# A change to a kernel

A Trainium2 kernel in Tile for eight cores. Each change is traced through the code before it is run; then its result is given, and at the end why.

## The inputs

From the reference program:

~~~python
kernel_name = 'mk_conv_preact_d2_conv_nchw256_r4_8675ad'
~~~

The reference program's inputs, by name, type and shape, before any split over the cores:

~~~text
x: bfloat16 [32, 64, 56, 56]
L0_conv_weight: bfloat16 [64, 64, 3, 3]
L0_conv_scale: bfloat16 [64]
L1_conv_v_reduce: bfloat16 [16, 64]
L1_conv_g_reduce: bfloat16 [16]
L1_conv_b_reduce: bfloat16 [16]
L1_conv_bn_gamma: bfloat16 [16]
L1_conv_bn_beta: bfloat16 [16]
L1_conv_bn_mean: bfloat16 [16]
L1_conv_bn_var: bfloat16 [16]
L1_conv_v_span: bfloat16 [784, 16]
L1_conv_g_span: bfloat16 [784]
L1_conv_b_span: bfloat16 [784]
~~~

## The kernel

This version passes the check below.

~~~python
import contextlib
import numpy as np
import ml_dtypes
from concourse import bass, mybir
from concourse.libnrt import PhysicalAddress, logical_to_physical_core_id, get_dma_mask_from_physical
BF = mybir.dt.bfloat16
F32 = mybir.dt.float32
AF = mybir.ActivationFunctionType
OP = mybir.AluOpType
E = mybir.EngineType
NP = 119
NQ = 117
NPC = 19
CHUNKS = [(0, 0, 1), (0, 1, 2), (0, 3, 3), (0, 6, 2), (1, 0, 3), (1, 3, 3), (1, 6, 1), (1, 7, 1)]
MAXR = 3
EPS = 1e-5
def input_shard_spec():
    return {"x": (("core_a", "core_b", "hbm"), None, None, None)}
def kernel(tc, ins, outs):
    nc = tc.nc
    out = outs[0]
    x = ins["x"]
    ident_d = nc.inline_tensor(np.eye(128, dtype=np.float32).astype(ml_dtypes.bfloat16), name="c_ident")
    pa = np.zeros((128, 128), np.float32)
    pb = np.zeros((128, 2, 128), np.float32)
    for i in range(128):
        for j in range(128):
            if i // 2 == j // 2:
                pa[i, j] = 0.5
            if (i % 64) // 2 == (j % 64) // 2:
                pb[i, j // 64, j] = 0.25
    pair_d = nc.inline_tensor(np.concatenate([pa, pb.reshape(128, 256)], axis=1), name="c_pair")
    e17 = np.zeros((17, NP), np.float32)
    mk = np.zeros((NP, 7), np.float32)
    for f in range(7):
        for j in range(17):
            e17[j, f * 17 + j] = 1.0
            mk[f * 17 + j, 6 - f] = 1.0
    e17_d = nc.inline_tensor(e17, name="c_e17")
    mk_d = nc.inline_tensor(mk, name="c_mask")
    Wp = nc.dram_tensor("wp_tab", [11, 16, 19 * 17], BF)
    Xd = [nc.dram_tensor(f"xpatch{P}", [3, 1241, 128], BF) for P in range(2)]
    recv = [nc.dram_tensor(f"recv{k}", [7, 128, 392 * n], BF) for k, (P, r0, n) in enumerate(CHUNKS)]
    with contextlib.ExitStack() as st:
        cpool = st.enter_context(tc.tile_pool(name="const", bufs=1))
        xpool = st.enter_context(tc.tile_pool(name="xp", bufs=1))
        wk = st.enter_context(tc.tile_pool(name="wk", bufs=2))
        xtp = st.enter_context(tc.tile_pool(name="xt", bufs=2))
        up = st.enter_context(tc.tile_pool(name="u", bufs=3))
        ps8 = st.enter_context(tc.psum_pool(name="ps8", bufs=1))
        rot = [0, 0]
        def banks2():
            j = (rot[0] + 1) // 2 % 3
            rot[0] = 2 * ((rot[0] + 1) // 2) + 2
            return ps8.tile([128, 2, 512], F32, name=f"pair{j}", offset=4096 * j)
        def bank_of6(dt=F32):
            j = rot[0] % 6
            rot[0] += 1
            return ps8.tile([128, 2048 // mybir.dt.size(dt)], dt, name=f"one{j}_{mybir.dt.size(dt)}", offset=2048 * j)
        def bank_small():
            j = 6 + rot[1] % 2
            rot[1] += 1
            return ps8.tile([128, 512], F32, name=f"small{j}", offset=2048 * j)
        xin = [xpool.tile([128, 56, 56], BF, name=f"xin{P}") for P in range(2)]
        def load_x(P):
            for h in range(2):
                nc.sync.dma_start(out=xin[P][:, 28 * h:28 * h + 28, :].rearrange("p h w -> p (h w)"),
                                  in_=x[2 * P:2 * P + 2, :, 28 * h:28 * h + 28, :].rearrange("b c h w -> (b c) (h w)"))
        load_x(0)
        csc = cpool.tile([64, 1], BF, name="csc")
        nc.scalar.dma_start(out=csc[:], in_=ins["L0_conv_scale"][:].rearrange("(p o) -> p o", o=1))
        ident = cpool.tile([128, 128], BF, name="ident")
        nc.scalar.dma_start(out=ident[:], in_=ident_d[:])
        cw = cpool.tile([64, 64, 9], BF, name="cw")
        nc.scalar.dma_start(out=cw[:], in_=ins["L0_conv_weight"][:].rearrange("o i kh kw -> o i (kh kw)"))
        pair = cpool.tile([128, 384], F32, name="pair")
        nc.scalar.dma_start(out=pair[:, :128], in_=pair_d[:, :128])
        epst = cpool.tile([128, 2], F32, name="epst")
        nc.vector.memset(epst[:, 0:1], EPS)
        nc.scalar.activation(out=epst[:, 1:2], in_=epst[:, 0:1], func=AF.Sqrt)
        vs = cpool.tile([112, 7, 16], BF, name="vs")
        load_x(1)
        nc.sync.dma_start(out=vs[:], in_=ins["L1_conv_v_span"][:].rearrange("(ki q) j -> q ki j", ki=7))
        gs = cpool.tile([112, 7], BF, name="gs")
        nc.sync.dma_start(out=gs[:], in_=ins["L1_conv_g_span"][:].rearrange("(ki q) -> q ki", ki=7), allow_slow_non_contiguous=True)
        bs = cpool.tile([112, 7], BF, name="bs")
        nc.sync.dma_start(out=bs[:], in_=ins["L1_conv_b_span"][:].rearrange("(ki q) -> q ki", ki=7), allow_slow_non_contiguous=True)
        vr = cpool.tile([16, 64], BF, name="vr")
        nc.sync.dma_start(out=vr[:], in_=ins["L1_conv_v_reduce"][:])
        sm = cpool.tile([16, 6], BF, name="sm")
        for i, n in enumerate(("g_reduce", "b_reduce", "bn_gamma", "bn_beta", "bn_mean", "bn_var")):
            nc.sync.dma_start(out=sm[:, i:i + 1], in_=ins["L1_conv_" + n][:].rearrange("(p o) -> p o", o=1))
        e17t = cpool.tile([17, NP], F32, name="e17t")
        nc.sync.dma_start(out=e17t[:], in_=e17_d[:])
        mask = cpool.tile([NP, 7], F32, name="mask")
        nc.sync.dma_start(out=mask[:], in_=mk_d[:])
        nc.sync.dma_start(out=pair[:, 128:], in_=pair_d[:, 128:])
        xs = [[xpool.tile([128, 30, 58], BF, name=f"xs{P}{h}") for h in range(2)] for P in range(2)]
        x1f = [xpool.tile([128, 3600], BF, name=f"x1n{P}") for P in range(2)]
        x1n = [t[:, :3360].rearrange("p (h w) -> p h w", w=60) for t in x1f]
        x1 = [xpool.tile([128, 56, 56], BF, name=f"x1_{P}") for P in range(2)]
        for P in range(2):
            for h in range(2):
                nc.gpsimd.memset(xs[P][h][:, 29 * h:29 * h + 1, :], 0.0)
                nc.gpsimd.memset(xs[P][h][:, :, 0:58:57], 0.0)
        zt = cpool.tile([128, 384], BF, name="zt")
        nc.gpsimd.memset(zt[:], 0.0)
        for P in range(2):
            nc.gpsimd.memset(x1n[P][:, :, 56:60], 0.0)
            nc.gpsimd.memset(x1f[P][:, 3360:], 0.0)
        zv = zt[:].rearrange("p (w c) -> p w c", w=3)
        nc.gpsimd.dma_start(out=Wp[0:2].rearrange("k g f -> (k g) f"), in_=zt[:32, :323])
        nc.gpsimd.dma_start(out=Wp[9:11].rearrange("k g f -> (k g) f"), in_=zt[:32, :323])
        for P in range(2):
            nc.gpsimd.dma_start(out=Xd[P][:, 0:61, :].rearrange("w r c -> r w c"), in_=zv[:61])
            nc.gpsimd.dma_start(out=Xd[P][:, 1181:1241, :].rearrange("w r c -> r w c"), in_=zv[:60])
        sgw = cpool.tile([64, 9, 2, 64], BF, name="sgw")
        dsc = cpool.tile([64, 64], BF, name="dsc")
        wc = cpool.tile([128, 9, 64], BF, name="wc")
        def conv_weights_a():
            for h in range(2):
                nc.scalar.activation(out=sgw[:, :, h, :], in_=cw[:].rearrange("o i k -> o k i"), func=AF.Sign)
            nc.vector.tensor_tensor(out=dsc[:], in0=ident[:64, :64], in1=csc[:, 0:1].to_broadcast([64, 64]), op=OP.mult)
        def conv_weights_b():
            ptw = banks2()
            for k in range(9):
                nc.tensor.matmul(ptw[:, k // 8, (k % 8) * 64:(k % 8) * 64 + 64], lhsT=sgw[:, k, :, :].rearrange("o h i -> o (h i)"),
                                 rhs=dsc[:], start=True, stop=True)
            nc.vector.tensor_copy(out=wc[:].rearrange("p k o -> p (k o)"), in_=ptw[:].rearrange("p a b -> p (a b)")[:, :576])
        R = {}
        load = [0.0, 0.0]
        sums = [cpool.tile([128, 2], F32, name=f"sums{P}") for P in range(2)]
        negm = [cpool.tile([128, 1], F32, name=f"negm{P}") for P in range(2)]
        def mean(P):
            for h in range(2):
                nc.vector.tensor_scalar(out=x1[P][:, 28 * h:28 * h + 28, :], in0=xin[P][:, 28 * h:28 * h + 28, :], scalar1=1.0, scalar2=0.0,
                                        op0=OP.mult, op1=OP.add, accum_out=sums[P][:, h:h + 1])
        def mean_pair(P):
            pm = bank_small()
            for h in range(2):
                nc.tensor.matmul(pm[:, :1], lhsT=pair[:, 0:128], rhs=sums[P][:, h:h + 1], start=(h == 0), stop=(h == 1))
            nc.vector.tensor_scalar(out=negm[P][:], in0=pm[:, :1], scalar1=-1.0 / 3136.0, scalar2=None, op0=OP.mult)
        def sign(P, h):
            for (o0, o1, r0) in (((1, 29, 0), (29, 30, 28)) if h == 0 else ((0, 29, 27),)):
                nc.scalar.activation(out=xs[P][h][:, o0:o1, 1:57], in_=xin[P][:, r0:r0 + o1 - o0, :], func=AF.Sign,
                                     bias=negm[P][:, :1], scale=1.0)
        stats = {}
        def conv(P, c):
            if c == 0:
                stats[P] = wk.tile([128, 2, 4, 6], F32, name="stats")
            h, l0 = c // 2, 14 * (c % 2)
            pc = [bank_of6() for _ in range(2)]
            for k in range(10):
                for b in range(2):
                    for s_ in range(2):
                        if k < 9:
                            kh, kw = k // 3, k % 3
                            lhsT = wc[64 * b:64 * b + 64, k, :]
                            rhs = xs[P][h][64 * b:64 * b + 64, l0 + 7 * s_ + kh:l0 + 7 * s_ + kh + 7, kw:kw + 56]
                        else:
                            lhsT = ident[64 * b:64 * b + 64, 64 * b:64 * b + 64]
                            rhs = xin[P][64 * b:64 * b + 64, 14 * c + 7 * s_:14 * c + 7 * s_ + 7, :]
                        nc.tensor.matmul(pc[b][64 * s_:64 * s_ + 64, :392], lhsT=lhsT, rhs=rhs, start=(k == 0), stop=(k == 9))
                yield
            for b in range(2):
                for s_ in range(2):
                    dst = x1[P][64 * b:64 * b + 64, 14 * c + 7 * s_:14 * c + 7 * s_ + 7, :].rearrange("p h w -> p (h w)")
                    src = pc[b][64 * s_:64 * s_ + 64, :392]
                    if b == 1 and s_ == 1:
                        nc.vector.tensor_copy(out=dst, in_=src)
                    else:
                        nc.scalar.copy(out=dst, in_=src)
                nc.vector.bn_stats(out=stats[P][:, b, c, :], in_=pc[b][:, :392])
        def normalize(P):
            mv = wk.tile([128, 2, 2], F32, name="mv")
            for b in range(2):
                nc.vector.bn_aggr(out=mv[:, b, :], in_=stats[P][:, b].rearrange("p a b -> p (a b)"))
            msq = wk.tile([128, 2], F32, name="msq")
            nc.vector.tensor_tensor(out=msq[:], in0=mv[:, :, 0], in1=mv[:, :, 0], op=OP.mult)
            nc.vector.tensor_tensor(out=mv[:, :, 1], in0=mv[:, :, 1], in1=msq[:], op=OP.add)
            yield
            pm = bank_small()
            for b in range(2):
                nc.tensor.matmul(pm[:, :2], lhsT=pair[:, 128 + 128 * b:256 + 128 * b], rhs=mv[:, b, :], start=(b == 0), stop=(b == 1))
            g = wk.tile([128, 5], F32, name="g5")
            nc.vector.tensor_copy(out=g[:, 0:2], in_=pm[:, :2])
            nc.vector.scalar_tensor_tensor(out=g[:, 2:3], in0=g[:, 0:1], scalar=g[:, 0:1], in1=g[:, 1:2], op0=OP.mult, op1=OP.subtract)
            yield
            nc.scalar.activation(out=g[:, 2:3], in_=g[:, 2:3], func=AF.Sqrt, scale=-1.0, bias=epst[:, 0:1])
            yield
            nc.vector.reciprocal(out=g[:, 3:4], in_=g[:, 2:3])
            nc.vector.scalar_tensor_tensor(out=g[:, 4:5], in0=g[:, 0:1], scalar=-1.0, in1=g[:, 3:4], op0=OP.mult, op1=OP.mult)
            for h in range(2):
                (nc.vector if P == 0 else nc.gpsimd).tensor_scalar(out=x1n[P][:, 28 * h:28 * h + 28, 0:56], in0=x1[P][:, 28 * h:28 * h + 28, :],
                                        scalar1=g[:, 3:4], scalar2=g[:, 4:5], op0=OP.mult, op1=OP.add)
            yield
        def transposes(P, h):
            xts = wk.tile([112, 3, 5, 128], BF, name="xts")
            for b in range(3):
                pt = bank_of6(BF)[:].rearrange("p (k c) -> p k c", c=128)
                for k in range(5):
                    o = 1680 * h + 3 * k + b
                    nc.tensor.transpose(pt[:, k, :], x1f[P][:, o:o + 15 * 127 + 1:15], ident[:])
                src = pt[:112, :5, :].rearrange("p k c -> p (k c)")
                dst = xts[:, b].rearrange("p k c -> p (k c)")
                yield
                nc.vector.tensor_copy(out=dst, in_=src)
                load[1] += 400
                nc.sync.dma_start(out=Xd[P][b, 61 + 560 * h:621 + 560 * h, :].rearrange("(p k) c -> p (k c)", k=5), in_=dst)
        def rmaps(P):
            pr = [bank_of6() for _ in range(2)]
            xr = x1n[P].rearrange("p (r f) (a t) -> p f t r a", f=7, t=3)
            for tt in range(3):
                for f in range(7):
                    for b in range(2):
                        nc.tensor.matmul(pr[b][:, 152 * tt:152 * tt + 152].rearrange("p (r a) -> p r a", a=NPC),
                                         lhsT=WR[64 * b:64 * b + 64, 17 * f:17 * f + 128],
                                         rhs=xr[64 * b:64 * b + 64, f, 2 - tt, :, 0:NPC], start=(f == 0), stop=(f == 6),
                                         skip_group_check=True)
            yield
            r = wk.tile([NP, 2, 456], BF, name="r", bufs=1)
            for b in range(2):
                nc.scalar.activation(out=r[:, b], in_=pr[b][:NP, :456], func=AF.Relu, bias=stv[:, 1:2], scale=stv[:, 0:1])
            R[P] = xpool.tile([NP, 7, 2, 3, 152], BF, name=f"R{P}")
            eng = nc.vector if P == 0 else nc.gpsimd
            load[0] += 811
            for n in range(7):
                eng.tensor_scalar(out=R[P][:, n].rearrange("p b t m -> p (b t m)"), in0=r[:].rearrange("p b m -> p (b m)"),
                                  scalar1=mask[:, n:n + 1], scalar2=None, op0=OP.mult)
        U = {}
        def load_xt(k):
            P, r0, nr = CHUNKS[k]
            xt = xtp.tile([NQ, MAXR, NPC, 128], BF, name="xt")
            s = Xd[P][0:1, 0, :]
            for rr in range(nr):
                for p in range(3):
                    srcap = bass.AP(tensor=s.tensor, offset=p * 1241 * 128 + 7 * (r0 + rr) * 20 * 128,
                                    ap=[[20 * 128, 13], [128, 3], [1, NPC * 128]])
                    nc.sync.dma_start(out=xt[39 * p:39 * p + 39, rr].rearrange("p n c -> p (n c)"), in_=srcap)
            return xt
        def ugen(k, tt, xt):
            nr = CHUNKS[k][2]
            u = up.tile([NP, MAXR * NPC, 128], BF, name="U")
            U[(k, tt)] = u
            m = nr * NPC * 2
            xv = xt[:, :nr].rearrange("p r n (b c) -> p (r n b) c", b=2)
            uv = u[:, :nr * NPC].rearrange("p n (b c) -> p (n b) c", b=2)
            for gp in range(8):
                ps = banks2()
                for gi in range(2):
                    g = 2 * gp + gi
                    nc.tensor.matmul(ps[:, gi, :4 * m].rearrange("p (n d) -> p n d", d=4), lhsT=T[:, tt, g, :],
                                     rhs=xv[:, :, 4 * g:4 * g + 4], start=True, stop=True)
                dst = uv[:, :, 8 * gp:8 * gp + 8].rearrange("p m (g d) -> p g m d", g=2)
                src = ps[:NP, :, :4 * m].rearrange("p g (m d) -> p g m d", d=4)
                ca, cd = 8 * m * 0.833 + 51, 8 * m * 1.04 + 65
                if load[0] + ca <= load[1] + cd:
                    nc.scalar.copy(out=dst, in_=src)
                    load[0] += ca
                else:
                    nc.vector.tensor_copy(out=dst, in_=src)
                    load[1] += cd
                yield
        def reduce(k, tt):
            P, r0, nr = CHUNKS[k]
            u = U.pop((k, tt))
            t = 2 - tt
            wn = NPC if 3 * (NPC - 1) + t < 56 else NPC - 1
            for rr in range(nr):
                ps = bank_small()
                for n in range(wn):
                    nc.tensor.matmul(ps[:, 14 * n:14 * n + 14].rearrange("p (b f) -> p b f", b=2), lhsT=u[:, rr * NPC + n, :],
                                     rhs=R[P][:, :, :, tt, (r0 + rr) * NPC + n].rearrange("p f b -> p b f"), start=True, stop=True,
                                     skip_group_check=True)
                    if n % 7 == 6:
                        yield
                for b in range(2):
                    src = ps[64 * b:64 * b + 64, :14 * wn].rearrange("p (w b f) -> p b f w", b=2, f=7)[:, b]
                    dst = x1[P][64 * b:64 * b + 64, 7 * (r0 + rr):7 * (r0 + rr) + 7, t:56:3]
                    nc.vector.tensor_tensor(out=dst, in0=src, in1=dst, op=OP.add)
                    load[1] += 133 * 1.04 + 65
                yield
        def drive(*gens, side=None):
            gens = [g for g in gens if g is not None]
            while gens:
                for g in list(gens):
                    try:
                        next(g)
                    except StopIteration:
                        gens.remove(g)
                if side is not None:
                    next(side, None)
        def steps(g, n):
            for _ in range(n):
                next(g, None)
        sq = cpool.tile([16, 64], F32, name="sq")
        ssr = cpool.tile([16, 1], F32, name="ssr")
        sqs = cpool.tile([112, 7, 16], F32, name="sqs")
        ss = cpool.tile([112, 7], F32, name="ss")
        tmp16 = cpool.tile([16, 2], F32, name="tmp16")
        st17 = cpool.tile([17, 2], F32, name="st17")
        nc.gpsimd.memset(st17[:, 0:1], 0.0)
        nc.gpsimd.memset(st17[:, 1:2], 1.0)
        wrd = cpool.tile([16, 2, 64], BF, name="wrd")
        WR = cpool.tile([128, 230], BF, name="WR")
        nc.gpsimd.memset(WR[:], 0.0)
        stv = cpool.tile([NP, 2], F32, name="stv")
        Wt = cpool.tile([112, 19, 17], BF, name="Wt")
        nc.gpsimd.memset(Wt[:], 0.0)
        T = cpool.tile([NQ, 3, 16, 128], BF, name="T")
        nc.gpsimd.memset(T[:, :, :, NP:], 0.0)
        def weights_a():
            nc.vector.tensor_tensor(out=sqs[:], in0=vs[:], in1=vs[:], op=OP.mult)
            nc.vector.tensor_reduce(out=ss[:], in_=sqs[:], axis=mybir.AxisListType.X, op=OP.add)
            nc.vector.tensor_tensor(out=sq[:], in0=vr[:], in1=vr[:], op=OP.mult)
            nc.vector.tensor_reduce(out=ssr[:], in_=sq[:], axis=mybir.AxisListType.X, op=OP.add)
            nc.scalar.activation(out=ss[:], in_=ss[:], func=AF.Sqrt)
            nc.scalar.activation(out=ssr[:], in_=ssr[:], func=AF.Sqrt)
            nc.scalar.activation(out=tmp16[:, 0:1], in_=sm[:, 5:6], func=AF.Sqrt, bias=epst[:16, 0:1])
        def weights_b():
            nc.vector.reciprocal(out=ss[:], in_=ss[:])
            nc.vector.tensor_tensor(out=ss[:], in0=ss[:], in1=gs[:], op=OP.mult)
            nc.vector.tensor_tensor(out=Wt[:, 6:13, 0:16], in0=vs[:], in1=ss[:].unsqueeze(2).to_broadcast([112, 7, 16]), op=OP.mult)
            nc.vector.tensor_copy(out=Wt[:, 6:13, 16], in_=bs[:])
            nc.sync.dma_start(out=Wp[2:9].rearrange("k g f -> (k g) f"), in_=Wt[:].rearrange("p e j -> p (e j)"))
            for qw in range(9):
                a, p = qw // 3, qw % 3
                src = Wp[0:1, :, 0:NP]
                srcap = bass.AP(tensor=src.tensor, offset=qw * 16 * 323, ap=[[17, 13], [323, 48], [1, NP]])
                nc.sync.dma_start(out=T[39 * p + a:39 * p + 39:3, :, :, :NP].rearrange("q t g f -> q (t g) f"), in_=srcap)
            nc.vector.reciprocal(out=ssr[:], in_=ssr[:])
            nc.vector.tensor_tensor(out=ssr[:], in0=ssr[:], in1=sm[:, 0:1], op=OP.mult)
            for h in range(2):
                nc.vector.tensor_scalar(out=wrd[:, h, :], in0=vr[:], scalar1=ssr[:, :1], scalar2=None, op0=OP.mult)
            nc.vector.reciprocal(out=tmp16[:, 0:1], in_=tmp16[:, 0:1])
            nc.vector.tensor_tensor(out=st17[:16, 0:1], in0=tmp16[:, 0:1], in1=sm[:, 2:3], op=OP.mult)
            nc.vector.tensor_tensor(out=tmp16[:, 1:2], in0=sm[:, 1:2], in1=sm[:, 4:5], op=OP.subtract)
            nc.vector.tensor_tensor(out=tmp16[:, 1:2], in0=tmp16[:, 1:2], in1=st17[:16, 0:1], op=OP.mult)
            nc.vector.tensor_tensor(out=st17[:16, 1:2], in0=tmp16[:, 1:2], in1=sm[:, 3:4], op=OP.add)
        def weights_c():
            pw = bank_small()
            nc.tensor.matmul(pw[:, :16], lhsT=wrd[:].rearrange("j h c -> j (h c)"), rhs=ident[:16, :16], start=True, stop=True)
            nc.vector.tensor_copy(out=WR[:, 102:118], in_=pw[:, :16])
            pst = bank_small()
            nc.tensor.matmul(pst[:NP, :2], lhsT=e17t[:], rhs=st17[:], start=True, stop=True)
            nc.vector.tensor_copy(out=stv[:], in_=pst[:NP, :2])
        ms = tc.manual_schedule(engines={E.PE, E.Activation, E.DVE, E.SP})
        ms.__enter__()
        mean(0)
        conv_weights_a()
        mean_pair(0)
        conv_weights_b()
        sign(0, 0)
        sign(0, 1)
        mean(1)
        weights_a()
        drive(conv(0, 0))
        mean_pair(1)
        weights_b()
        sign(1, 0)
        drive(conv(0, 1))
        sign(1, 1)
        drive(conv(0, 2))
        weights_c()
        drive(conv(0, 3))
        cv = [conv(1, c) for c in range(4)]
        nm = normalize(0)
        next(nm)
        steps(cv[0], 5)
        next(nm)
        next(nm)
        steps(cv[0], 4)
        drive(nm)
        drive(transposes(0, 0))
        drive(cv[0])
        drive(transposes(0, 1))
        xts_ = {0: load_xt(0)}
        drive(cv[1])
        drive(rmaps(0))
        xts_[1] = load_xt(1)
        drive(cv[2])
        drive(cv[3])
        def side():
            yield from normalize(1)
            for _ in range(24):
                yield
            for h in range(2):
                yield from transposes(1, h)
            yield from rmaps(1)
        sd = side()
        with tc.collective(replica_groups=[list(range(8))], shared_outs=[r_[:] for r_ in recv], sems=len(CHUNKS)) as cc:
            def send(k):
                P, r0, nr = CHUNKS[k]
                src = x1[P][:, 7 * r0:7 * (r0 + nr), :].rearrange("p h w -> p (h w)")
                for arm in tc.SwitchCoreId([E.Pool, E.SP], n=256):
                    rank = arm.logical % 8
                    base = arm.logical - rank
                    dst_p = logical_to_physical_core_id(base, arm.node_id_4)
                    pa_ = PhysicalAddress.from_phys(dst_p, node_id=arm.node_id_4)
                    if rank == 0:
                        if k == 0:
                            cc.wait_entry_barrier(synchronizes=[r_[:] for r_ in recv])
                        nc.sync.dma_start(out=out[2 * P:2 * P + 2, :, 7 * r0:7 * (r0 + nr), :].rearrange("b c h w -> (b c) (h w)"), in_=src)
                        inc = 0
                        for r in range(1, 8):
                            sp = logical_to_physical_core_id(base + r, arm.node_id_4)
                            inc += bin(get_dma_mask_from_physical(sp, dst_p)).count("1")
                        for j in ([k - 1] if k else []) + ([k] if k == len(CHUNKS) - 1 else []):
                            Pj, rj, nj = CHUNKS[j]
                            cc.wait_inc(cc.sems[j], inc, acquire=[recv[j][:]])
                            dstap = bass.AP(tensor=out[0:1, 0:1, 0:1, 0:1].tensor, offset=(4 + 2 * Pj) * 64 * 3136 + 7 * rj * 56,
                                            ap=[[3136, 128], [4 * 64 * 3136, 7], [1, 392 * nj]])
                            nc.sync.dma_start(out=dstap, in_=recv[j][:].rearrange("r p f -> p r f"))
                    else:
                        cc.remote_dma(recv[k][rank - 1], src, remote_sem=cc.sems[k], pid=pa_.pnc, routing_id=pa_.rid,
                                      dma_engine_mask=get_dma_mask_from_physical(int(arm) % 128, dst_p))
            prev = None
            for k in range(len(CHUNKS)):
                if k + 1 < len(CHUNKS) and k + 1 not in xts_:
                    xts_[k + 1] = load_xt(k + 1)
                for tt in range(3):
                    drive(ugen(k, tt, xts_[k]), reduce(*prev) if prev else None, side=sd)
                    if prev and prev[1] == 2:
                        send(prev[0])
                    prev = (k, tt)
            drive(reduce(*prev))
            send(prev[0])
        ms.__exit__(None, None, None)
~~~

## The check

Each version is built for the chip and then run in the instruction-level simulator with its race detector on. The run must end, and the outputs must be finite and agree with the reference within bounds. A version can fail by a data race, a semaphore race, a deadlock, NaN or inf, wrong values, a read of memory that it has not written, or a refusal by the build. The simulator fills memory that was never written with NaN and refuses most reads of bytes that still belong to an earlier tile. Tile gives a tile its slot at its first write; tiles of one tag take their slots in the order in which the code first writes them, while other ready work may be reordered; a deadlock over slots is found when the kernel is built.

## Change 1, to the kernel above

~~~diff
--- before.py
+++ after.py
@@ -22,14 +22,14 @@
     x = ins["x"]
     ident_d = nc.inline_tensor(np.eye(128, dtype=np.float32).astype(ml_dtypes.bfloat16), name="c_ident")
     pa = np.zeros((128, 128), np.float32)
-    pb = np.zeros((128, 2, 128), np.float32)
+    pb = np.zeros((128, 128), np.float32)
     for i in range(128):
         for j in range(128):
             if i // 2 == j // 2:
                 pa[i, j] = 0.5
             if (i % 64) // 2 == (j % 64) // 2:
-                pb[i, j // 64, j] = 0.25
-    pair_d = nc.inline_tensor(np.concatenate([pa, pb.reshape(128, 256)], axis=1), name="c_pair")
+                pb[i, j] = 0.25
+    pair_d = nc.inline_tensor(np.concatenate([pa, pb], axis=1), name="c_pair")
     e17 = np.zeros((17, NP), np.float32)
     mk = np.zeros((NP, 7), np.float32)
     for f in range(7):
@@ -57,34 +57,34 @@
             j = rot[0] % 6
             rot[0] += 1
             return ps8.tile([128, 2048 // mybir.dt.size(dt)], dt, name=f"one{j}_{mybir.dt.size(dt)}", offset=2048 * j)
-        def bank_small():
+        def bank_small(dt=F32):
             j = 6 + rot[1] % 2
             rot[1] += 1
-            return ps8.tile([128, 512], F32, name=f"small{j}", offset=2048 * j)
+            return ps8.tile([128, 2048 // mybir.dt.size(dt)], dt, name=f"small{j}_{mybir.dt.size(dt)}", offset=2048 * j)
         xin = [xpool.tile([128, 56, 56], BF, name=f"xin{P}") for P in range(2)]
         def load_x(P):
             for h in range(2):
                 nc.sync.dma_start(out=xin[P][:, 28 * h:28 * h + 28, :].rearrange("p h w -> p (h w)"),
                                   in_=x[2 * P:2 * P + 2, :, 28 * h:28 * h + 28, :].rearrange("b c h w -> (b c) (h w)"))
         load_x(0)
-        csc = cpool.tile([64, 1], BF, name="csc")
-        nc.scalar.dma_start(out=csc[:], in_=ins["L0_conv_scale"][:].rearrange("(p o) -> p o", o=1))
-        ident = cpool.tile([128, 128], BF, name="ident")
-        nc.scalar.dma_start(out=ident[:], in_=ident_d[:])
         cw = cpool.tile([64, 64, 9], BF, name="cw")
         nc.scalar.dma_start(out=cw[:], in_=ins["L0_conv_weight"][:].rearrange("o i kh kw -> o i (kh kw)"))
-        pair = cpool.tile([128, 384], F32, name="pair")
+        pair = cpool.tile([128, 256], F32, name="pair")
         nc.scalar.dma_start(out=pair[:, :128], in_=pair_d[:, :128])
+        ident = cpool.tile([128, 128], BF, name="ident")
+        nc.gpsimd.dma_start(out=ident[:], in_=ident_d[:])
+        csc = cpool.tile([64, 1], BF, name="csc")
+        nc.gpsimd.dma_start(out=csc[:], in_=ins["L0_conv_scale"][:].rearrange("(p o) -> p o", o=1))
         epst = cpool.tile([128, 2], F32, name="epst")
         nc.vector.memset(epst[:, 0:1], EPS)
         nc.scalar.activation(out=epst[:, 1:2], in_=epst[:, 0:1], func=AF.Sqrt)
         vs = cpool.tile([112, 7, 16], BF, name="vs")
-        load_x(1)
         nc.sync.dma_start(out=vs[:], in_=ins["L1_conv_v_span"][:].rearrange("(ki q) j -> q ki j", ki=7))
         gs = cpool.tile([112, 7], BF, name="gs")
         nc.sync.dma_start(out=gs[:], in_=ins["L1_conv_g_span"][:].rearrange("(ki q) -> q ki", ki=7), allow_slow_non_contiguous=True)
         bs = cpool.tile([112, 7], BF, name="bs")
         nc.sync.dma_start(out=bs[:], in_=ins["L1_conv_b_span"][:].rearrange("(ki q) -> q ki", ki=7), allow_slow_non_contiguous=True)
+        load_x(1)
         vr = cpool.tile([16, 64], BF, name="vr")
         nc.sync.dma_start(out=vr[:], in_=ins["L1_conv_v_reduce"][:])
         sm = cpool.tile([16, 6], BF, name="sm")
@@ -99,12 +99,12 @@
         x1f = [xpool.tile([128, 3600], BF, name=f"x1n{P}") for P in range(2)]
         x1n = [t[:, :3360].rearrange("p (h w) -> p h w", w=60) for t in x1f]
         x1 = [xpool.tile([128, 56, 56], BF, name=f"x1_{P}") for P in range(2)]
+        zt = cpool.tile([128, 384], BF, name="zt")
+        nc.gpsimd.memset(zt[:], 0.0)
         for P in range(2):
             for h in range(2):
                 nc.gpsimd.memset(xs[P][h][:, 29 * h:29 * h + 1, :], 0.0)
                 nc.gpsimd.memset(xs[P][h][:, :, 0:58:57], 0.0)
-        zt = cpool.tile([128, 384], BF, name="zt")
-        nc.gpsimd.memset(zt[:], 0.0)
         for P in range(2):
             nc.gpsimd.memset(x1n[P][:, :, 56:60], 0.0)
             nc.gpsimd.memset(x1f[P][:, 3360:], 0.0)
@@ -131,6 +131,7 @@
         load = [0.0, 0.0]
         sums = [cpool.tile([128, 2], F32, name=f"sums{P}") for P in range(2)]
         negm = [cpool.tile([128, 1], F32, name=f"negm{P}") for P in range(2)]
+        posm = cpool.tile([128, 1], F32, name="posm")
         def mean(P):
             for h in range(2):
                 nc.vector.tensor_scalar(out=x1[P][:, 28 * h:28 * h + 28, :], in0=xin[P][:, 28 * h:28 * h + 28, :], scalar1=1.0, scalar2=0.0,
@@ -139,8 +140,20 @@
             pm = bank_small()
             for h in range(2):
                 nc.tensor.matmul(pm[:, :1], lhsT=pair[:, 0:128], rhs=sums[P][:, h:h + 1], start=(h == 0), stop=(h == 1))
+            if P == 1:
+                nc.vector.tensor_scalar(out=posm[:], in0=pm[:, :1], scalar1=1.0 / 3136.0, scalar2=None, op0=OP.mult)
+                return
             nc.vector.tensor_scalar(out=negm[P][:], in0=pm[:, :1], scalar1=-1.0 / 3136.0, scalar2=None, op0=OP.mult)
         def sign(P, h):
+            if P == 1:
+                sg = wk.tile([128, 29, 56], BF, name="sg", bufs=1)
+                o0, r0 = (1, 0) if h == 0 else (0, 27)
+                src = xin[P][:, r0:r0 + 29, :]
+                dst = xs[P][h][:, o0:o0 + 29, 1:57]
+                nc.gpsimd.tensor_scalar(out=dst, in0=src, scalar1=posm[:, :1], scalar2=None, op0=OP.is_gt)
+                nc.gpsimd.tensor_scalar(out=sg[:], in0=src, scalar1=posm[:, :1], scalar2=None, op0=OP.is_lt)
+                nc.gpsimd.tensor_tensor(out=dst, in0=dst, in1=sg[:], op=OP.subtract)
+                return
             for (o0, o1, r0) in (((1, 29, 0), (29, 30, 28)) if h == 0 else ((0, 29, 27),)):
                 nc.scalar.activation(out=xs[P][h][:, o0:o1, 1:57], in_=xin[P][:, r0:r0 + o1 - o0, :], func=AF.Sign,
                                      bias=negm[P][:, :1], scale=1.0)
@@ -164,12 +177,10 @@
                 yield
             for b in range(2):
                 for s_ in range(2):
-                    dst = x1[P][64 * b:64 * b + 64, 14 * c + 7 * s_:14 * c + 7 * s_ + 7, :].rearrange("p h w -> p (h w)")
-                    src = pc[b][64 * s_:64 * s_ + 64, :392]
-                    if b == 1 and s_ == 1:
-                        nc.vector.tensor_copy(out=dst, in_=src)
-                    else:
-                        nc.scalar.copy(out=dst, in_=src)
+                    nc.scalar.copy(out=x1[P][64 * b:64 * b + 64, 14 * c + 7 * s_:14 * c + 7 * s_ + 7, :].rearrange("p h w -> p (h w)"),
+                                   in_=pc[b][64 * s_:64 * s_ + 64, :392])
+            yield
+            for b in range(2):
                 nc.vector.bn_stats(out=stats[P][:, b, c, :], in_=pc[b][:, :392])
         def normalize(P):
             mv = wk.tile([128, 2, 2], F32, name="mv")
@@ -180,10 +191,11 @@
             nc.vector.tensor_tensor(out=mv[:, :, 1], in0=mv[:, :, 1], in1=msq[:], op=OP.add)
             yield
             pm = bank_small()
+            nc.tensor.matmul(pm[:, :4], lhsT=pair[:, 128:256], rhs=mv[:].rearrange("p b s -> p (b s)"), start=True, stop=True)
+            yield
+            g = wk.tile([128, 5], F32, name="g5")
             for b in range(2):
-                nc.tensor.matmul(pm[:, :2], lhsT=pair[:, 128 + 128 * b:256 + 128 * b], rhs=mv[:, b, :], start=(b == 0), stop=(b == 1))
-            g = wk.tile([128, 5], F32, name="g5")
-            nc.vector.tensor_copy(out=g[:, 0:2], in_=pm[:, :2])
+                nc.vector.tensor_copy(out=g[64 * b:64 * b + 64, 0:2], in_=pm[64 * b:64 * b + 64, 2 * b:2 * b + 2])
             nc.vector.scalar_tensor_tensor(out=g[:, 2:3], in0=g[:, 0:1], scalar=g[:, 0:1], in1=g[:, 1:2], op0=OP.mult, op1=OP.subtract)
             yield
             nc.scalar.activation(out=g[:, 2:3], in_=g[:, 2:3], func=AF.Sqrt, scale=-1.0, bias=epst[:, 0:1])
@@ -197,7 +209,7 @@
         def transposes(P, h):
             xts = wk.tile([112, 3, 5, 128], BF, name="xts")
             for b in range(3):
-                pt = bank_of6(BF)[:].rearrange("p (k c) -> p k c", c=128)
+                pt = (bank_of6(BF) if b < 2 else bank_small(BF))[:].rearrange("p (k c) -> p k c", c=128)
                 for k in range(5):
                     o = 1680 * h + 3 * k + b
                     nc.tensor.transpose(pt[:, k, :], x1f[P][:, o:o + 15 * 127 + 1:15], ident[:])
@@ -344,45 +356,54 @@
             pst = bank_small()
             nc.tensor.matmul(pst[:NP, :2], lhsT=e17t[:], rhs=st17[:], start=True, stop=True)
             nc.vector.tensor_copy(out=stv[:], in_=pst[:NP, :2])
+        def warm(n):
+            pw = bank_small()
+            for _ in range(n):
+                nc.tensor.matmul(pw[:, :384], lhsT=zt[:, :128], rhs=zt[:, :384], start=True, stop=True)
         ms = tc.manual_schedule(engines={E.PE, E.Activation, E.DVE, E.SP})
         ms.__enter__()
+        warm(22)
         mean(0)
         conv_weights_a()
         mean_pair(0)
         conv_weights_b()
         sign(0, 0)
         sign(0, 1)
+        warm(6)
         mean(1)
         weights_a()
-        drive(conv(0, 0))
+        cv = {(P, c): conv(P, c) for P in range(2) for c in range(4)}
+        steps(cv[0, 0], 11)
         mean_pair(1)
         weights_b()
+        drive(cv[0, 0])
         sign(1, 0)
-        drive(conv(0, 1))
+        drive(cv[0, 1])
         sign(1, 1)
-        drive(conv(0, 2))
+        drive(cv[0, 2])
         weights_c()
-        drive(conv(0, 3))
-        cv = [conv(1, c) for c in range(4)]
+        drive(cv[0, 3])
         nm = normalize(0)
         next(nm)
-        steps(cv[0], 5)
+        steps(cv[1, 0], 11)
         next(nm)
-        next(nm)
-        steps(cv[0], 4)
+        steps(cv[1, 1], 10)
         drive(nm)
         drive(transposes(0, 0))
-        drive(cv[0])
+        rot[0] -= 2
         drive(transposes(0, 1))
+        drive(cv[1, 0])
         xts_ = {0: load_xt(0)}
-        drive(cv[1])
+        steps(cv[1, 1], 1)
+        steps(cv[1, 2], 10)
+        drive(cv[1, 1])
         drive(rmaps(0))
+        drive(cv[1, 2])
         xts_[1] = load_xt(1)
-        drive(cv[2])
-        drive(cv[3])
+        drive(cv[1, 3])
         def side():
             yield from normalize(1)
-            for _ in range(24):
+            for _ in range(28):
                 yield
             for h in range(2):
                 yield from transposes(1, h)
~~~

### Trace

1. The diff, hunk by hunk.
 - `pb` becomes [128,128], and `pair_d` becomes [128,256].
 - `bank_small` takes a dtype; its names become `small{j}_{size}` at the same offsets, banks 6 and 7.
 - `ident` and `csc` load from gpsimd, `pair` is 256 wide, and `load_x(1)` comes after `vs`, `gs`, `bs`.
 - The `zt` memset moves earlier.
 - `posm` is new; `mean_pair(1)` writes it, not `negm[1]`.
 - `sign(1,h)` runs on gpsimd with a tile `sg` (bufs=1).
 - `conv` copies on ScalarE only, then yields, then runs `bn_stats`.
 - `normalize` uses one matmul into `pm[:, :4]` and one extra yield.
 - `transposes` takes `bank_small(BF)` for b=2.
 - `warm` is new; the main sequence is reordered, with `rot[0] -= 2`; the side delay goes from 24 to 28.

2. Pair matrix. Does the single matmul give the same sums? Old block b had 0.25 only in columns j with `j // 64 == b`, so rows 64b..64b+63 of the result held the statistics of `mv[:, b]`. Now column 2b+s of `pm` is the pair sum of `mv[:, b, s]` on every row, and `g[64 * b:64 * b + 64, 0:2]` takes columns 2b and 2b+1 of its own half. Both halves of `g` are written before `g[:, 0:1]` is read. The columns 128:256 are loaded by `nc.sync.dma_start(out=pair[:, 128:], in_=pair_d[:, 128:])`, 128 columns on both sides. Same values.

3. Sign on gpsimd. Row ranges: h=0 writes rows 1..29 from input rows 0..28, as the old pieces (1,29,0) and (29,30,28) together did; h=1 writes rows 0..28 from 27..55. The zeroed rows, 0 of h=0 and 29 of h=1, and columns 0 and 57 stay untouched. Value: (x > m) - (x < m) is the sign of x - m, and 1, 0, -1 are exact in bf16. `posm` is `pm` times 1/3136, the negative of the old bias. All operands are SBUF; `pm` in PSUM is read by VectorE only, which satisfies the PSUM page of the Trainium skill that GpSimd cannot touch PSUM.

4. Is the in-place `tensor_tensor(out=dst, in0=dst, in1=sg[:])` ordered? Each Q7 core reads only the partitions it wrote itself, and Tile tracks the read after write besides. `sg` has one slot: the h=1 `is_lt` waits for the h=0 subtract, which does not depend on h=1. No cycle. `conv(1,*)` is emitted after both `sign(1,*)` calls, so it depends on the data.

5. `warm`. Who writes `zt` first? `nc.gpsimd.memset(zt[:], 0.0)` covers all 384 columns, under the same name, before `warm(22)`. Output is 384 fp32 columns, 1536 bytes of a 2048-byte bank. Nobody reads `pw`; a later tile in bank 6 follows it on PE with start=True. Here the dead result harms nothing.

6. Small banks in sequence: warm 6, mean_pair(0) 7, warm 6, mean_pair(1) 7, weights_c 6 and 7, normalize(0) 6, transposes(0,0) 7, transposes(0,1) 6, normalize(1) 7. Each earlier tile's reader is emitted before its bank returns: `stv` is copied before the bf16 tile in 7, and `drive(nm)` copies `pm` before the bf16 tile in 6. The bf16 tile uses 640 x 2 = 1280 bytes.

7. Large banks. `conv_weights_b` takes 0,1 (rot 2); conv(0,0) 2,3; conv(0,1) 4,5; conv(0,2) 0,1; conv(0,3) 2,3 (rot 10). cv[1,0] takes 4,5 and stops after 11 steps, copies done, `bn_stats` pending. cv[1,1] takes 0,1 (rot 14), ten steps, not evacuated.

8. Does `rot[0] -= 2` land on a live bank? transposes(0,0) takes 2 and 3 (rot 16) and bank 7. Back to 14, transposes(0,1) takes 2 and 3 again, after the first call was driven to its end. Without the subtraction it would have met 4,5, still owed to `bn_stats`. Then `drive(cv[1, 0])` reads 4,5, and cv[1,2] takes 4,5 at rot 16 (rot 18). `steps(cv[1, 1], 1)` and `drive(cv[1, 1])` finish 0,1 before rmaps(0) takes them (rot 20). cv[1,2] finishes 4,5, cv[1,3] takes 2,3 (rot 22). The first `banks2` computes 23//2 % 3 = 2, banks 4,5, free.

9. Yield counts. `conv` yields ten times in the loop and once after the copies; `steps(...,11)` stops right there, and the final drive emits `bn_stats`. All eight `bn_stats` for P=1 are emitted before `sd` starts normalize(1). For P=0, `drive(cv[0, 3])` comes before `next(nm)`. `mv` and `stats` have two slots. Good.

10. Side schedule. normalize(1) now has 5 yields, then 28, six in transposes, one in rmaps: steps 1..40, rest at 41. Drives last nine rounds (eight yields and the end); k=0 and k=1 give 54. `load_xt(4)` is emitted at the start of k=3, after at least 54 + 27 rounds, so `Xd[1]` is already written, and `R[1]` exists before `reduce(4, ...)`.

11. Can b=2 in side collide with `reduce` over a small bank? h=0 b=2 is step 36, round 9 of k=1, tt=0; reduce(0,2) with one row ended at round 4. At step 37 reduce(1,0) takes the other bank, and side then copies its tile. At step 39 (round 3) reduce's first row has emitted its adds before side takes the next bank; at round 4 reduce takes the bank opposite to side's, and side copies in that round. For large banks, one `banks2` falls between each side allocation and its read, and the rounding `(rot + 1) // 2` skips the pair in use. rmaps(1) at step 40 takes one pair, and ugen of step 41 takes the next. No slot cycle.

12. PSUM readers in conv: ScalarE copies and VectorE `bn_stats` share a bank, which the PSUM page of the Trainium skill calls a collision if simultaneous; Tile orders same-bank accesses of two engines.

13. Other places. `ident` and `csc` are plain copies, legal on gpsimd, and written before `dsc`, transposes and weights_c read them. `negm[1]` is never accessed. `load_x(1)` still precedes mean(1). Space: `sg` adds 29 x 56 x 2 = 3248 bytes, `pair` drops 512. Large tiles: xp 78,944, xt 29,184, U 43,776, xts 7,680, r 1,824, constants about 22,000; roughly 183,500 against about 208 KiB, a wide margin.

14. Weighing. No fault was met. The riskiest access is transposes(0,1) on banks 2,3 while 0,1 and 4,5 are owed; `rot[0] -= 2` after a fully driven transposes(0,0) closes it. Residual risk lies in builder checks on the gpsimd compare operations. A pass is expected.

Verdict before the run: it passes the check (chance of passing: 85 in 100).

### Result

The version passed the check.

## Why change 1 passed

A near version deadlocked:

~~~text
concourse.bass_interp.DeadlockException: Deadlock detected!
Tile one4_2_631 (needed by I-632, InstMatmult from kernel.py::215) is waiting for a slot of tag 'offset=8192 bytes=2048 bufs=1 align_bytes=32' of pool 'ps8' (bufs=1); all of that tag's slots are held by one4_4_506.
If the tiles on a line above must be live at the same time, raise bufs= for their tag or give some of them another tag.
If tiles on the same bytes must be live at the same time, give one of them other bytes, for example with offset= or a larger ring window.
Core 0, ins I-633, InstMatmult from kernel.py::215 deadlocked waiting for instruction I-632, InstMatmult from kernel.py::215 to start in instruction I-633
[cut]
~~~

From that version to this one:

~~~diff
--- before.py
+++ after.py
@@ -391,4 +391,5 @@
         drive(nm)
         drive(transposes(0, 0))
+        rot[0] -= 2
         drive(transposes(0, 1))
         drive(cv[1, 0])
~~~

When `drive(transposes(0, 0))` starts, `rot[0]` is 14. Banks 0 and 1 hold `cv[1, 1]`, which has not been copied out. Banks 4 and 5 hold `cv[1, 0]`: its ScalarE copies are emitted, but its `bn_stats` is emitted only in the later `drive(cv[1, 0])`. Of the six large banks only 2 and 3 are free.

The first call takes 2 and 3 and leaves `rot[0]` at 16. `rot[0] -= 2` sets it back to 14, so `transposes(0, 1)` uses 2 and 3 again. Their readers, the `tensor_copy` instructions of the first call, are already emitted. The third tile of each call goes to a small bank.

The near version lacks only that line. Its `transposes(0, 1)` therefore starts at bank 4, offset 8192, as the message prints: `one4_2_631` (bf16) waits for the slot held by `one4_4_506` (fp32). The message does not name the holder's reader, but by the rotation counter the holder is the first bank of `cv[1, 0]`: the only earlier `one4_4` tile, of `conv(0, 1)`, had all its readers emitted before.

The rule comes from the code and the message: a slot is freed after its last reader, and here that reader is emitted behind the waiting transposes. `tc.manual_schedule` lists PE and DVE, so program order likely keeps `bn_stats` behind the new transposes' own copies on DVE, which closes the cycle.

On a chip. No chip run of this version is shown, and a pass in the simulator leaves that open.

The trace in hindsight. Step 8 decided it: it names banks 4 and 5 as "still owed to `bn_stats`" without the subtraction, and the near version's message shows that slot, offset 8192.

Step 11 is false in "one `banks2` falls between each side allocation and its read". The h=0, b=1 tile is taken at side step 35, round 8, and copied at step 36, round 9, where `ugen` only ends and takes no bank. The order still holds.

Step 10's "Drives last nine rounds" is not true of every drive: `reduce` yields three times per row, so beside a three-row chunk (the first such drive is k=2, tt=1) it yields nine times and the drive lasts ten rounds. The 54 rounds of k=0 and k=1 and the "at least 54 + 27" still hold.

Step 13's "roughly 183,500" leaves out `sg`: the listed items give 183,408 bytes, and with its 3,248 about 186,656, still far below 208 KiB.

The pass settles the open doubt about builder checks on the gpsimd compares.

To carry over. When generators that hold rotating PSUM banks are left half-driven across other allocations, replay the rotation counter and check that each new tile's bank has had its last reader emitted already.
